# Re-pacing the GpSimd queue's dispatch scatters and expert-output sends in the expert phase, with two more expert turns unrolled statically

A Trainium2 kernel in raw Bass, reviewed for correctness before it was run.

## The reference

~~~python
import numpy as np
import jax
import jax.numpy as jnp
def _softmax(x, axis=-1):
    return jax.nn.softmax(x, axis=axis)
def _gelu(x):
    return jax.nn.gelu(x, approximate=True)
def _silu(x):
    return jax.nn.silu(x)
def _sigmoid(x):
    return jax.nn.sigmoid(x)
def _layernorm(x, axis=-1, eps=1e-05):
    m = jnp.mean(x, axis=axis, keepdims=True)
    v = jnp.var(x, axis=axis, keepdims=True)
    return (x - m) / jnp.sqrt(v + eps)
def _scatter_add(tgt, idx, src, axis=0):
    return tgt.at[idx].add(src)
def _segment_sum(src, seg, n):
    return jax.ops.segment_sum(src, seg, n)
kernel_name = 'mk_adaln_d1_jaxref_r8_ad3f20'
def setup_inputs(seed: int=0):
    np.random.seed(seed)
    _w = jnp.asarray
    def _L0_attn_setup():
        import jax, jax.numpy as jnp
        import numpy as np
        NUM_HEADS = 16
        LN_EPS = 1e-05
        key = jax.random.key(seed)
        ks = jax.random.split(key, 5)
        B, S, E = (4, 128, 128)
        x = jax.random.normal(ks[0], (B, S, E), dtype=jnp.float32)
        Wq = jax.random.normal(ks[1], (E, E), dtype=jnp.float32) * E ** (-0.5)
        Wk = jax.random.normal(ks[2], (E, E), dtype=jnp.float32) * E ** (-0.5)
        Wv = jax.random.normal(ks[3], (E, E), dtype=jnp.float32) * E ** (-0.5)
        Wo = jax.random.normal(ks[4], (E, E), dtype=jnp.float32) * E ** (-0.5)
        gamma = jnp.ones((E,), dtype=jnp.float32)
        beta = jnp.zeros((E,), dtype=jnp.float32)
        return {'x': x, 'Wq': Wq, 'Wk': Wk, 'Wv': Wv, 'Wo': Wo, 'gamma': gamma, 'beta': beta}
    _L0_attn_in = _L0_attn_setup()
    def _L0_ffn_setup():
        import jax, jax.numpy as jnp
        import numpy as np
        E, K = (8, 2)
        key = jax.random.key(seed)
        ks = jax.random.split(key, 5)
        B, S, H, I = (2, 128, 128, 512)
        scale_h = 1.0 / np.sqrt(H)
        scale_i = 1.0 / np.sqrt(I)
        return {'hidden_states': jax.random.normal(ks[0], (B, S, H), jnp.float32), 'conf_w': jax.random.normal(ks[1], (E, H), jnp.float32) * 0.1 * scale_h, 'conf_b': jnp.zeros((E,), jnp.float32), 'gate_w': jax.random.normal(ks[2], (E, I, H), jnp.float32) * scale_h, 'up_w': jax.random.normal(ks[3], (E, I, H), jnp.float32) * scale_h, 'down_w': jax.random.normal(ks[4], (E, H, I), jnp.float32) * scale_i, 'wealth': jnp.ones((E,), jnp.float32)}
    _L0_ffn_in = _L0_ffn_setup()
    _L0_c = _w((lambda *s: np.random.randn(*s).astype(np.float32) * 0.05)(8, 128))
    _L0_wmod = _w((lambda *s: np.random.randn(*s).astype(np.float32) * 0.05)(128, 6 * 128) * 128 ** (-0.5))
    _d = {'L0_attn_x': _L0_attn_in['x'], 'L0_attn_Wq': _L0_attn_in['Wq'], 'L0_attn_Wk': _L0_attn_in['Wk'], 'L0_attn_Wv': _L0_attn_in['Wv'], 'L0_attn_Wo': _L0_attn_in['Wo'], 'L0_attn_gamma': _L0_attn_in['gamma'], 'L0_attn_beta': _L0_attn_in['beta'], 'L0_ffn_conf_w': _L0_ffn_in['conf_w'], 'L0_ffn_conf_b': _L0_ffn_in['conf_b'], 'L0_ffn_gate_w': _L0_ffn_in['gate_w'], 'L0_ffn_up_w': _L0_ffn_in['up_w'], 'L0_ffn_down_w': _L0_ffn_in['down_w'], 'L0_ffn_wealth': _L0_ffn_in['wealth'], 'L0_c': _L0_c, 'L0_wmod': _L0_wmod}
    _x0 = _d['L0_attn_x']
    _d['L0_attn_x'] = jax.random.normal(jax.random.fold_in(jax.random.key(seed), 1), (8, 512, 128), dtype=_x0.dtype)
    del _x0
    return _d
def reference(L0_attn_x, L0_attn_Wq, L0_attn_Wk, L0_attn_Wv, L0_attn_Wo, L0_attn_gamma, L0_attn_beta, L0_ffn_conf_w, L0_ffn_conf_b, L0_ffn_gate_w, L0_ffn_up_w, L0_ffn_down_w, L0_ffn_wealth, L0_c, L0_wmod):
    def _L0_attn_ref(x, Wq, Wk, Wv, Wo, gamma, beta):
        import jax, jax.numpy as jnp
        import numpy as np
        NUM_HEADS = 16
        LN_EPS = 1e-05
        B, S, E = x.shape
        H = NUM_HEADS
        D = E // H
        scale = 1.0 / D ** 0.5
        q = x @ Wq.T
        k = x @ Wk.T * scale
        v = x @ Wv.T
        qh = q.reshape(B, S, H, D)
        kh = k.reshape(B, S, H, D)
        qk = jnp.einsum('bthd,bshd->bhts', qh, kh)
        causal = jnp.tril(jnp.ones((S, S), dtype=bool))
        qk = jnp.where(causal, qk, -jnp.inf)
        attn = jax.nn.softmax(qk, axis=-1)
        vh = v.reshape(B, S, D, H)
        qkv = jnp.einsum('bsdh,bhts->bthd', vh, attn)
        qkv = qkv.reshape(B, S, E)
        mu = jnp.mean(qkv, axis=-1, keepdims=True)
        var = jnp.mean(jnp.square(qkv - mu), axis=-1, keepdims=True)
        ln = (qkv - mu) * jax.lax.rsqrt(var + LN_EPS) * gamma + beta
        return ln @ Wo.T
    def _L0_ffn_ref(hidden_states, conf_w, conf_b, gate_w, up_w, down_w, wealth):
        import jax, jax.numpy as jnp
        import numpy as np
        E, K = (8, 2)
        x = hidden_states
        confidences = jax.nn.sigmoid(jnp.einsum('bsh,eh->bse', x, conf_w) + conf_b)
        bids = confidences * wealth
        top_bids, selected_experts = jax.lax.top_k(bids, K)
        sorted_bids = -jnp.sort(-bids, axis=-1)
        payments = jnp.broadcast_to(sorted_bids[..., K:K + 1], top_bids.shape)
        routing_weights = jax.nn.softmax(top_bids, axis=-1)
        combine = jnp.sum(jax.nn.one_hot(selected_experts, E, dtype=x.dtype) * routing_weights[..., None], axis=2)
        def ffn(gw, uw, dw):
            g = jnp.einsum('bsh,ih->bsi', x, gw)
            u = jnp.einsum('bsh,ih->bsi', x, uw)
            return jnp.einsum('bsi,hi->bsh', jax.nn.silu(g) * u, dw)
        expert_out = jax.vmap(ffn)(gate_w, up_w, down_w)
        output = jnp.einsum('ebsh,bse->bsh', expert_out, combine)
        return output
    x = L0_attn_x
    mod = (_silu(L0_c) @ L0_wmod).reshape(L0_c.shape[0], 6, 1, -1)
    sa, ca, ga, sb, cb, gb = (mod[:, 0], mod[:, 1], mod[:, 2], mod[:, 3], mod[:, 4], mod[:, 5])
    ga = (2 * (ga >= 0) - 1) * jnp.maximum(jnp.abs(ga), 0.25)
    gb = (2 * (gb >= 0) - 1) * jnp.maximum(jnp.abs(gb), 0.25)
    h = _layernorm(x, axis=-1) * (1 + ca) + sa
    x = x + ga * _L0_attn_ref(h, L0_attn_Wq, L0_attn_Wk, L0_attn_Wv, L0_attn_Wo, L0_attn_gamma, L0_attn_beta)
    h = _layernorm(x, axis=-1) * (1 + cb) + sb
    x = x + gb * _L0_ffn_ref(h, L0_ffn_conf_w, L0_ffn_conf_b, L0_ffn_gate_w, L0_ffn_up_w, L0_ffn_down_w, L0_ffn_wealth)
    return x
_drawn_inputs = setup_inputs
def setup_inputs(seed=0):
    import zlib
    import numpy as np
    out = dict(_drawn_inputs(seed))
    spreads = {'L0_attn_gamma': (1.0, 0.2),
     'L0_attn_beta': (0.0, 0.33),
     'L0_ffn_conf_b': (0.0, 0.1),
     'L0_ffn_wealth': (1.0, 0.2)}
    factors = {}
    for name, (base, spread) in spreads.items():
        noise = np.random.default_rng([zlib.crc32(name.encode()), seed]).standard_normal(out[name].shape)
        drawn = base * np.exp(spread * noise) if base else spread * noise
        out[name] = jnp.asarray(drawn.astype(out[name].dtype))
    for name, factor in factors.items():
        out[name] = (out[name] * factor).astype(out[name].dtype)
    return out
~~~

## The kernel before

This version passed the check below.

Parts that the change does not touch are left out, as marked.

~~~python
from contextlib import ExitStack
import concourse.bass as bass
from concourse import mybir
ALU = mybir.AluOpType
ACT = mybir.ActivationFunctionType
AX = mybir.AxisListType
F32 = mybir.dt.float32
BF16 = mybir.dt.bfloat16
I32 = mybir.dt.int32
P = 128
B = 8
S = 512
E = 128
H = 16
D = E // H
TB = S // P
G = 4
J = H // G
NT = B * TB
PARTS = 3
MPARTS = 2
KROWS = D * PARTS * PARTS
KALL = MPARTS + KROWS
TRIO = 3
KMASK = KALL + -(-P // TRIO)
SPAN = 50
FAINT = -24
PAT = 64
STEPS = B * G
SOFTMAX_SCALE = float(D) ** -0.5
EPS = 1e-5
BIG = -1.0e30
NAT = 11
UNITS = 10
NBANKS, TBANKS = 4, 2
CHUNKS = (0, 1, 3, 2)
NX = 8
FF = 512
FC = FF // P
REGION = B * S + P
ROW = 132
TOK = B * S
FTILES = (2 * TOK) // P + NX - 1
PAIR = 2 * TB
YROWS = 2 * TOK + 2 * NX * P + TB
XROWS = NX * REGION + NX * P
U = 6
TURNS = -(-FTILES // U)
LAST = FTILES - U * (TURNS - 1)
LINKS = 27
HEAD = 5
FULL_B = 5
N1 = U * HEAD
N2 = FTILES - N1
HEAD_ALL = HEAD + 2
N_ALL = U * HEAD_ALL
Y = 2 * U
assert N1 * P <= 2 * S * FULL_B - NX * (P - 1)
C_TOK, C_E0, C_W0, C_W1 = 128, 129, 130, 131
def nat_blocks(k):
    if k < 4:
        return [(0, k, 3, 512)]
    if k < 8:
        return [(0, k - 4, 2, 384)]
    if k < 10:
        return [(0, 2 * (k - 8), 1, 256), (256, 2 * (k - 8) + 1, 1, 256)]
    return [(P * j, j, 0, P) for j in range(J)]
def exp_blocks(u):
    if u < J:
        return [(0, u, 0)]
    if u < 2 * J:
        return [(0, u - J, 1), (384, u - J, 3)]
    return [(0, 2 * (u - 2 * J), 2), (256, 2 * (u - 2 * J) + 1, 2)]
def probs_block(sb):
    return {0: (0, 512, J), 1: (512 * J, 512, 2 * J), 3: (512 * J + 384, 512, 2 * J), 2: (1024 * J, 256, UNITS)}[sb]
def freed_by(unit, units, banks):
    return banks if unit >= banks else units - max(u for u in range(units) if u % banks == unit) + unit
def adaln_attention_moe(nc, x, cT, wmod, wqT, wkT, wvT, woT, gamma, beta,
                        confT, conf_b, wealth, gateT, upT, downT, out):
    qd = nc.dram_tensor("q_parts_dram", [B * H, PARTS, D, S], BF16, kind="Internal").ap()
    kd = nc.dram_tensor("k_parts_dram", [B * H, D, PARTS, S], BF16, kind="Internal").ap()
    xd = nc.dram_tensor("dispatched", [XROWS, ROW], F32, kind="Internal").ap()
    yd = nc.dram_tensor("expert_out", [YROWS, E], F32, kind="Internal").ap()
    with ExitStack() as ctx:
        def sb(name, shape, dt=F32):
            return ctx.enter_context(nc.sbuf_tensor(name, shape, dt))
        sems = {}
        def sem(name):
            sems[name] = ctx.enter_context(nc.semaphore(name))
            return sems[name]
        psN = ctx.enter_context(nc.psum_tensor("psN", [P, NBANKS, 512], F32))
        psT = ctx.enter_context(nc.psum_tensor("psT", [P, TBANKS, 512], F32))
        psO = ctx.enter_context(nc.psum_tensor("psO", [P, 512], F32))
        psM = ctx.enter_context(nc.psum_tensor("psM", [P, 512], F32))
        xall = sb("xall", [P, B, TB, E])
        qst_all = sb("qst_all", [P, G, J, S], BF16)
        kst_all = sb("kst_all", [P, G, J, S], BF16)
        qst = [qst_all[:, g] for g in range(G)]
        kst = [kst_all[:, g] for g in range(G)]
        probs = sb("probs", [P, 2, UNITS * 512])
        vaug = sb("vaug", [P, TB, H, 32])
        vtmp = sb("vtmp", [P, TB, H, D])
        qparts = sb("qparts", [P, PARTS, S], BF16)
        kparts = sb("kparts", [P, PARTS, S], BF16)
        qres = sb("qres", [P, S])
        kres = sb("kres", [P, S])
        hT = sb("hT", [P, S])
        xn = sb("xn", [P, TB, E])
        oT = sb("oT", [P, S])
        on = sb("on", [P, TB, E])
        onn = sb("onn", [P, TB, E])
        lnT = sb("lnT", [P, S])
        proj = sb("proj", [P, TB, E])
        rec = sb("rec", [P, TB, J])
        negm = sb("negm", [P, 2, J, TB])
        mparts = sb("mparts", [P, MPARTS, J, TB], BF16)
        mrow = sb("mrow", [MPARTS * J * TB, P], BF16)
        st = sb("st", [P, TB, 6])
        mv = sb("mv", [P, B, TB, 2])
        vare = sb("vare", [P, B, TB])
        rstd = sb("rstd", [P, B, TB])
        shiftX = sb("shiftX", [P, B, TB])
        stO = sb("stO", [P, TB, 6])
        mvO = sb("mvO", [P, TB, 2])
        vareO = sb("vareO", [P, TB])
        rstdO = sb("rstdO", [P, TB])
        shift2, shiftO = (sb(n, [P, TB]) for n in ("shift2", "shiftO"))
        neghalf = sb("neghalf", [P, B, TB])
        identf = sb("identf", [P, P])
        identb = sb("identb", [P, P], BF16)
# ... lines 131 to 166 left out
        en = sb("en", [P, TB, NX])
        bids, masked_b, t2, t3, first, second, both = (
            sb(n, [P, TB, NX]) for n in ("bids", "masked_b", "t2", "t3", "first", "second", "both"))
        taken = sb("taken", [P, TB + 1, NX])
        tok = sb("tok", [P, NT])
# ... lines 172 to 206 left out
        xg_in = [sem(f"xg_in{i}") for i in range(U)]
        xgT_full, xgT_ready, ew_ready, g_full, u_full, sg_ready, hh_ready = (
            sem("xgT_full"), sem("xgT_ready"), sem("ew_ready"), sem("g_full"), sem("u_full"), sem("sg_ready"),
            sem("hh_ready"))
        y_full, dsc_chain, y_ready = sem("y_full"), sem("dsc_chain"), sem("y_ready")
        y_out = [sem(f"y_out{i}") for i in range(Y)]
        yp_in = [sem(f"yp_in{i}") for i in range(B)]
# ... lines 214 to 232 left out
        nat_full, nat_done = sem("nat_full"), sem("nat_done")
        m_chain, m_parts, mT_full, m_row = sem("m_chain"), sem("m_parts"), sem("mT_full"), sem("m_row")
        m_in = [sem(f"m_in{g}") for g in range(G)]
        t_full, exp_done = sem("t_full"), sem("exp_done")
        pv_done, oT_ready, og_full, og_rec, og_done = (
            sem("pv_done"), sem("oT_ready"), sem("og_full"), sem("og_rec"), sem("og_done"))
        so_chain, rso_chain, rso_ready, onn_ready = sem("so_chain"), sem("rso_chain"), sem("rso_ready"), sem("onn_ready")
        lnT_full, lnT_ready, wo_full, proj_ready, x1_ready = (
            sem("lnT_full"), sem("lnT_ready"), sem("wo_full"), sem("proj_ready"), sem("x1_ready"))
        out_done = sem("out_done")
        banks = [psN[:, i] for i in range(NBANKS)] + [psT[:, i] for i in range(TBANKS)]
        psG, psU, psX = banks[0:2], banks[2:4], banks[5][:, 0:P]
        psY = psO[:, 0:E]
        psF = banks[0:4]
        abs8, clamp8, sign8 = (probs[0:B, 1, i * 4 * E:(i + 1) * 4 * E].rearrange("p (i e) -> p i e", i=4)
                               for i in range(3))
        wm = probs[:, 0, 0:6 * E]
        rowsel = down_w[0:B, NX - 2:NX].rearrange("p e c f -> p (e c f)").rearrange("p (b t) -> p b t", b=B)
        space_p = [probs[:, 1, :], 0]
        space_w = [probs[:, 0, :], 0]
        space_k = [kst_all[:].rearrange("p g j s -> p (g j s)").bitcast(F32), 0]
        space_x = [xn[:].rearrange("p n e -> p (n e)"), 0]
        space_q = [qst_all[:].rearrange("p g j s -> p (g j s)").bitcast(F32), 0]
        def carve(space, *shape):
            n = 1
            for d in shape:
                n *= d
            v = space[0][:, space[1]:space[1] + n]
            space[1] += n
            if len(shape) == 1:
                return v
            names = "abc"[:len(shape)]
            return v.rearrange("p (" + " ".join(names) + ") -> p " + " ".join(names),
                               **dict(zip(names, shape)))
        sg, hh = ([carve(space_p, FF) for _ in range(2)] for _ in range(2))
        ew = [carve(space_w, 2, FF) for _ in range(2)]
        xgT = [carve(space_p, P) for _ in range(2)]
        passed_by, tile_used, tile_row, tile_e = (carve(space_x, n) for n in (N2 * NX, N2, N2, FTILES))
        over_thr = passed_by[:, 0:NX * NT].rearrange("p (e i) -> p e i", e=NX)
        xg = [carve(space_k, ROW) for _ in range(U)]
        ysb = [carve(space_k, E) for _ in range(Y)]
        padrows = carve(space_q, 2 * NX, ROW)
        rows_last = carve(space_k, TB, ROW)
        def h_bank(b):
            return psT[:, 0] if isinstance(b, int) and b == B - 2 else psM
        def k_bank(b):
            return psT[:, 0] if isinstance(b, int) and b == 0 else psM
        mod_bank = psT[0:B, 1]
        def rows_of(b):
            return rows_last if b == B - 1 else rows[b % 2]
        yp = [probs[:, b // 4, b % 4 * 2 * TB * E:(b % 4 + 1) * 2 * TB * E].rearrange("p (k n e) -> p k n e", k=2, n=TB)
              for b in range(B)]
        def slots_of(b):
            return slots_last if b == B - 1 else slots[b % 2]
        def dispatched_before(eng, b):
            for i in range(2):
                eng.wait_ge(dispatched[i], 16 * 2 * TB * len(range(i, b, 2)))
        passed = {e: sem(f"passed_{e}") for e in ("sp", "pe", "dve", "pool")}
        def hold(name, eng, s, value):
            eng.wait_ge(s, value)
            if not isinstance(value, int):
                eng.sem_inc(passed[name], 1)
        def step_at(b, g, n):
            return b + (g + n) // G, (g + n) % G
        def has_earlier(b):
            return not (isinstance(b, int) and b == 0)
        def there(b, g, n):
            return not isinstance(b, int) or 0 <= G * b + g + n < STEPS
        def has_batch(b):
            return not isinstance(b, int) or 0 <= b < B
        EARLY = 4
        FILL_LOAD, FILL_UNIT, FILL_MAX = 12, 4, 12
        LATER = {0: 4, 1: 5, 2: 6, 4: 7}
        SCATTERS = ((3, 0), (3, 4), (3, 8), (0, 3), (0, 9), (1, 2), (1, 9), (2, 4))
        IN_LAST = sum(g == G - 1 for g, _ in SCATTERS)
        IN_TAIL = (1, 3, 5, 7, 9)
        NEXT_TAIL = (12, 13, 14, 15, 16, 17, 18, 19)
        LAST_TAIL = (19, 20, 21, 21, 22, 23, 24, 25)
        NO_SEND = (13, 15, 17, 19, 21, 23, 25)
        TWO_SENDS = (26, 28, 30, 32, 34, 36, 38)
        def all_steps(step):
            for s in range(STEPS):
                step(s // G, s % G)
        def y_at(i, u):
            if isinstance(i, int) and i < HEAD_ALL:
                return (U * i + u) % Y, (U * i + u) // Y
            return u, i + (len(range(u, N_ALL, Y)) - HEAD_ALL)
        def pairs_in(eng, first):
            for u in range(Y):
                sent = len(range(u, N_ALL, Y))
                if u < U:
                    sent += TURNS - HEAD_ALL - (u >= LAST)
                eng.wait_ge(y_out[u], 16 * sent)
            for b in range(first, B, 2):
                eng.dma_start(yp[b].rearrange("p k n e -> p (k n e)"),
                              yd[b * P * PAIR:(b + 1) * P * PAIR, :].rearrange("(p r) e -> p (r e)", r=PAIR)
                              ).then_inc(yp_in[b], 16)
        block = ctx.enter_context(nc.Block())
        @block.sync
        def _(sp):
            def x_load(b):
                sp.dma_start(xall[:, b], x[b].rearrange("(n p) e -> p n e", p=P)).then_inc(x_in[b], 16)
            def max_zero(g):
                sp.dma_start(qst[g][0:MPARTS].rearrange("p j (n t) -> p (j n) t", t=P),
                             zero_b[0:MPARTS].unsqueeze(1).broadcast_to([MPARTS, J * TB, P])).then_inc(st_in[g], 16)
            sp.dma_start(cs[:], cT).then_inc(c_in, 16)
            x_load(0)
            sp.dma_start(wm, wmod).then_inc(wm_in, 16)
            for dst, src in ((wq, wqT), (wk, wkT), (wv, wvT), (wo, woT)):
                sp.dma_start(dst[:], src).then_inc(w_in, 16)
            sp.dma_start(gam[:], gamma).then_inc(w_in, 16)
            sp.dma_start(bet[:], beta).then_inc(w_in, 16)
            sp.wait_ge(zeroed, 5)
            sp.wait_ge(ones_set, 1)
            sp.dma_start(kst_all[0:MPARTS].rearrange("p g j (n t) -> p (g j n) t", t=P),
                         ones_b[:].unsqueeze(1).broadcast_to([MPARTS, H * TB, P])).then_inc(ones_in, 16)
            for g in range(G):
                max_zero(g)
            x_load(1)
            sp.dma_start(conf_w[:], confT).then_inc(fc_in, 16)
            sp.dma_start(confb[:], conf_b).then_inc(fc_in, 16)
            sp.dma_start(wealth_bc[:], wealth.broadcast_to([P, NX])).then_inc(fc_in, 16)
            for b in range(2, 4):
                x_load(b)
            def q_out(b, i, ready):
                sp.wait_ge(ready, b + 1)
                sp.dma_start(qd[b * H:(b + 1) * H, i], qparts[:, i, :]).then_inc(qk_out, 16)
            def k_out(b, i, ready):
                sp.wait_ge(ready, b + 1)
                sp.dma_start(kd[b * H:(b + 1) * H, :, i].rearrange("h d t -> (h d) t"), kparts[:, i, :]).then_inc(qk_out, 16)
            def stacks_in(b, g):
                max_zero(g)
                parts_in(b, g)
            def parts_in(b, g):
                heads = slice(b * H + g * J, b * H + (g + 1) * J)
                q_rows = qd[heads].rearrange("j a d t -> (a d) j t")
                k_rows = kd[heads].rearrange("j d b t -> (d b) j t")
                for i in range(PARTS):
                    sp.dma_start(qst[g][MPARTS + i:KALL:PARTS], q_rows).then_inc(st_in[g], 16)
                    sp.dma_start(kst[g][MPARTS + i * D * PARTS:MPARTS + (i + 1) * D * PARTS], k_rows).then_inc(st_in[g], 16)
            def max_rows(b, g):
                hold("sp", sp, m_row, 4 * b + g + 1)
                for a in range(MPARTS):
                    sp.dma_start(qst[g][a:a + 1].rearrange("p j (n t) -> p (j n) t", t=P),
                                 mrow[a * J * TB:(a + 1) * J * TB, :]).then_inc(m_in[g], 16)
            def step(b, g):
                if there(b, g, -1) and there(b, g, 3):
                    if g == 1:
                        hold("sp", sp, qk_out, 96 * (b + 2))
                    hold("sp", sp, t_full, UNITS * (4 * b + g))
                    stacks_in(*step_at(b, g, 3))
                if there(b, g, 1):
                    max_rows(*step_at(b, g, 1))
                if g == 0 and has_batch(b + 1):
                    for i in range(PARTS):
# ... lines 388 to 428 left out
            for j in range(N1):
                tile_in(*divmod(j, U))
                if N1 - 7 <= j < N1 - 3:
                    pads_out_of(2 * (j - N1 + 7))
# ... lines 433 to 436 left out
            for j in range(N1, N_ALL):
                tile_in(*divmod(j, U))
            with sp.Fori(HEAD_ALL, TURNS - 1) as i:
                for u in range(U):
                    tile_in(i, u)
# ... lines 442 to 449 left out
        def _(pe):
# ... lines 451 to 546 left out
            def experts(b):
                if h_bank(b) is psM:
                    take((z_ready, b + 1))
                else:
                    pe.wait_ge(h2T_ready, b + 1)
                pe.matmul(h_bank(b)[:, 0:TB * NX], onesrow[:], confb[:].unsqueeze(1).broadcast_to([1, TB, NX]),
# ... lines 553 to 557 left out
            def rank(b):
                if h_bank(b) is psM:
                    take((r_chain, LINKS * b + 21))
                else:
                    pe.wait_ge(z_ready, b + 1)
                pe.wait_ge(taken_chain, 5 * b + 6)
# ... lines 564 to 823 left out
            L = B - 1
# ... lines 825 to 852 left out
            def gate_up(i, u):
                j, par = U * i + u, u % 2
                pe.wait_ge(xgT_ready, j + 1)
                if isinstance(i, int) and j == 0:
                    pe.wait_ge(ew_first, 1)
                else:
                    pe.wait_ge(ew_ready, j)
                if not (isinstance(i, int) and j < 2):
                    pe.wait_ge(hh_ready, j - 1)
                for half, bank, full in ((0, psG, g_full), (1, psU, u_full)):
                    for c in range(FC):
                        mm = pe.matmul(bank[par][:, c * P:(c + 1) * P], ew[par][:, half, c * P:(c + 1) * P], xgT[par],
                                       start=True, stop=True)
                    mm.then_inc(full, 1)
            def down(i, u):
# ... lines 868 to 870 left out
                if not (isinstance(i, int) and j == 0):
                    pe.wait_ge(y_ready, j)
                for c in range(FC):
                    mm = pe.matmul(psY, hh[par][:, c * P:(c + 1) * P], down_w[:, bass.ds(e, 1), c, :],
                                   start=(c == 0), stop=(c == FC - 1))
                mm.then_inc(y_full, 1)
            def at(i, u):
                return i + u // U, u % U
            def turn(i, last=False):
                for u in range(LAST if last else U):
                    if not (last and u == LAST - 1):
                        turn_in(*at(i, u + 1))
# ... lines 883 to 887 left out
            for j in range(N1):
                turn_in(*divmod(j + 1, U))
                gate_up(*divmod(j, U))
                between(j)
                if j > 0:
                    down(*divmod(j - 1, U))
            pe.wait_ge(tiles_ready, 2)
            for i in range(HEAD, HEAD_ALL):
                turn(i)
            with pe.Fori(HEAD_ALL, TURNS - 1) as i:
                turn(i)
            turn(TURNS - 1, last=True)
            down(TURNS - 1, LAST - 1)
        @block.scalar
        def _(act):
# ... lines 903 to 952 left out
            def place_v(b):
                act.wait_ge(v_tmp, b + 1)
                if isinstance(b, int) and b == 0:
                    act.wait_ge(vaug_set, 2)
                else:
                    act.wait_ge(pv_done, 16 * b)
                nc.scalar.activation(vaug[:, :, :, 0:D], vtmp[:], ACT.Copy).then_inc(v_ready, 1)
            def keep_max(b, g):
                act.wait_ge(mT_full, 4 * b + g + 1)
                s = 4 * b + g
                if not (isinstance(b, int) and s == 0):
                    pb, pg = (b, g - 1) if g else (b - 1, G - 1)
                    act.wait_ge(m_in[pg], 16 * MPARTS * (pb + 1))
                nc.scalar.activation(mrow[:], psM[:].bitcast(BF16)[0:MPARTS * J * TB, 0:P], ACT.Copy).then_inc(m_row, 1)
# ... lines 967 to 989 left out
            def keep_z(b):
                act.wait_ge(z_full, b + 1)
                if has_earlier(b):
                    act.wait_ge(r_chain, LINKS * (b - 1) + 1 if isinstance(b, int) else LINKS * b)
                nc.scalar.activation(en[:].rearrange("p n e -> p (n e)"), h_bank(b)[:, 0:TB * NX], ACT.Exp, scale=-1.0
                                     ).then_inc(z_ready, 1)
# ... lines 996 to 1127 left out
            L = B - 1
# ... lines 1129 to 1145 left out
            def keep_weights(i, u):
                j, par = U * i + u, u % 2
                e = act.value_load(tile_w_i[0:1, bass.ds(j, 1)], min_val=0, max_val=NX - 1)
                if not (isinstance(i, int) and j < 2):
                    act.wait_ge(u_full, j - 1)
                nc.scalar.activation(ew[par][:].rearrange("p k f -> p (k f)"),
                                     gu_w[:, bass.ds(e, 1)].rearrange("p o k f -> p (o k f)"), ACT.Copy).then_inc(ew_ready, 1)
            def silu(i, u):
                j, par = U * i + u, u % 2
                act.wait_ge(g_full, j + 1)
                if not (isinstance(i, int) and j < 2):
                    act.wait_ge(hh_ready, j - 1)
                nc.scalar.activation(sg[par], psG[par], ACT.Silu).then_inc(sg_ready, 1)
            def at(i, u):
                return i + u // U, u % U
            def turn(i, last=False):
                for u in range(LAST if last else U):
                    if not (last and u == LAST - 1):
                        keep_weights(*at(i, u + 1))
# ... lines 1165 to 1168 left out
            for j in range(N1):
                if j == N1 - 1:
                    act.wait_ge(tiles_ready, 2)
                keep_weights(*divmod(j + 1, U))
                silu(*divmod(j, U))
                between(j)
            for i in range(HEAD, HEAD_ALL):
                turn(i)
            with act.Fori(HEAD_ALL, TURNS - 1) as i:
                turn(i)
            turn(TURNS - 1, last=True)
# ... lines 1180 to 1187 left out
        def _(dve):
            V = nc.vector
# ... lines 1190 to 1271 left out
            def over(ap, shape):
                return ap.unsqueeze(2).broadcast_to(shape)
            grid = [P, TB, NX]
            def route(b, i):
                def done(n):
                    hold("dve", dve, r_chain, LINKS * b + n)
                def last(ins):
                    ins.then_inc(r_chain, 1)
                slot = h_bank(b)[:, 0:TB * NX].rearrange("p (n e) -> p n e", n=TB)
                if i == 0:
                    hold("dve", dve, z_ready, b + 1)
# ... lines 1283 to 1286 left out
                if i == 2:
                    done(2)
                    last(V.tensor_tensor(bids[:], t3[:], wealth_bc[:].unsqueeze(1).broadcast_to(grid), ALU.mult))
                for at, src, pick, best, rk in ((3, bids, first, best1, rank1), (9, masked_b, second, best2, rank2)):
                    if i == at:
                        done(at)
# ... lines 1293 to 1305 left out
                if i == 8:
                    done(8)
                    last(V.scalar_tensor_tensor(out=masked_b[:], in0=first[:], scalar=BIG, in1=bids[:],
                                                op0=ALU.mult, op1=ALU.add))
                if i == 14:
                    done(14)
                    last(V.tensor_tensor(both[:], first[:], second[:], ALU.add))
                if i == 15:
                    done(15)
# ... lines 1315 to 1323 left out
                if i == 19:
                    hold("dve", dve, slot_full, b + 1)
                    last(V.tensor_tensor(t2[:], first[:], slot, ALU.mult))
                if i == 20:
                    last(V.tensor_tensor(t3[:], second[:], slot, ALU.mult))
                if i == 21:
                    done(19)
# ... lines 1331 to 1556 left out
            def head_shares():
# ... lines 1558 to 1560 left out
                link(V.tensor_tensor(own, own, nfull[:], ALU.min))
            def table(js, n, first):
                w = js.stop - js.start
                wide = [P, w, NX]
# ... lines 1565 to 1569 left out
                link(V.tensor_reduce(used, v, axis=AX.X, op=ALU.add))
                if first is None:
                    link(V.tensor_tensor(used, jv[:, 0:w], used, ALU.subtract))
                else:
                    link(V.scalar_tensor_tensor(out=used, in0=jv[:, 0:w], scalar=first, in1=used, op0=ALU.add,
                                                op1=ALU.subtract))
                link(V.tensor_scalar(row, tile_e[:, js], float(REGION), None, ALU.mult))
# ... lines 1577 to 1634 left out
            L = B - 1
# ... lines 1636 to 1687 left out
            def keep_tile(i, u):
                j, par = U * i + u, u % 2
                dve.wait_ge(xgT_full, j + 1)
                if not (isinstance(i, int) and j < 2):
                    dve.wait_ge(u_full, j - 1)
                V.tensor_copy(xgT[par], psX).then_inc(xgT_ready, 1)
            def multiply(i, u):
                j, par = U * i + u, u % 2
                dve.wait_ge(sg_ready, j + 1)
                dve.wait_ge(u_full, j + 1)
                if not (isinstance(i, int) and j < 2):
                    dve.wait_ge(y_full, j - 1)
# ... lines 1700 to 1717 left out
            def weigh(i, u):
                j = U * i + u
                dve.wait_ge(y_full, j + 1)
                dve.wait_ge(dsc_chain, 5 * j + 5)
                V.tensor_scalar(ysb[y_at(i, u)[0]], psY, dsc[u][:, 3:4], None, ALU.mult).then_inc(y_ready, 1)
            def at(i, u):
                return i + u // U, u % U
            def turn(i, last=False):
                for u in range(LAST if last else U):
                    if not (last and u == LAST - 1):
                        keep_tile(*at(i, u + 1))
# ... lines 1729 to 1732 left out
            for j in range(N1):
                keep_tile(*divmod(j + 1, U))
                ahead(j)
                multiply(*divmod(j, U))
                behind(j)
                if j > 0:
                    weigh(*divmod(j - 1, U))
                weights(*divmod(j, U))
            for i in range(HEAD, HEAD_ALL):
                turn(i)
            with dve.Fori(HEAD_ALL, TURNS - 1) as i:
                turn(i)
            turn(TURNS - 1, last=True)
# ... lines 1746 to 1754 left out
        def _(pool):
# ... lines 1756 to 1767 left out
            def pattern(t, fills, done):
                off = KALL - PAT
                for i, fill in enumerate(fills):
                    gp.affine_select(out=t[PAT:P], in_=t[PAT:P], compare_op=ALU.not_equal, fill=fill, base=TRIO * off - i,
                                     pattern=[[1, P]], channel_multiplier=-TRIO).then_inc(pat_chain, 1)
# ... lines 1773 to 1778 left out
            def inv_std(m2, ve, rs, chain, ready):
                gp.tensor_scalar(ve, m2, EPS, None, ALU.add).then_inc(chain[0], 1)
                hold("pool", pool, *chain)
                n = neghalf[:, 0] if len(ve.shape) == 2 else neghalf[:, 0:ve.shape[1]]
                gp.tensor_tensor(rs, ve, n, ALU.pow).then_inc(ready, 1)
            def x_inv(batches, n):
# ... lines 1785 to 1817 left out
            def count(b):
# ... lines 1819 to 1825 left out
                for n in range(TB):
                    hold("pool", pool, taken_chain, 5 * b + 2 + n)
                    gp.tensor_tensor(taken[:, n + 1], taken[:, n], both[:, n], ALU.add).then_inc(taken_chain, 1)
            def scatter(b, i):
                n, k = divmod(i, 2)
                hold("pool", pool, r_chain, LINKS * (b + 1))
                gp.indirect_dma_start(xd[:, :], bass.IndirectOffsetOnAxis(ap=slots_of(b)[:, k, n:n + 1], axis=0),
                                      rows_of(b)[:, n, :], None).then_inc(dispatched[b % 2], 16)
            def scatter_at(b, g, unit):
                i = SCATTERS.index((g, unit))
                sent = b - 2 if g == 3 else b - 3
                if has_batch(sent):
                    if unit:
                        pool.wait_ge(exp_done, UNITS * (4 * b + g) + unit)
                    scatter(sent, i)
            def step(b, g):
                if g == 0:
                    if has_batch(b - 2):
                        h_scale(b - 2)
                    if has_batch(b + 1) and has_earlier(b):
                        low(b + 1, qres, qparts, q_mid, q_parts)
                    if has_batch(b - 2):
                        h_shift(b - 2)
                    scatter_at(b, g, 3)
                    if has_batch(b + 1):
                        low(b + 1, kres, kparts, k_mid, k_parts)
                    scatter_at(b, g, 9)
                elif g == 1:
                    scatter_at(b, g, 2)
                    if has_batch(b - 1):
                        o_inv(b - 1)
                    if has_batch(b - 2):
                        count(b - 2)
                    if b == 0:
                        x_inv(slice(2, B), 3)
                        x_shift(slice(2, B))
                    scatter_at(b, g, 9)
                elif g == 2:
                    scatter_at(b, g, 4)
                    if has_batch(b - 1):
                        add_attn(b - 1)
                elif g == 3:
                    scatter_at(b, g, 0)
                    scatter_at(b, g, 4)
                    if has_batch(b - 1):
                        h_inv(b - 1)
                    scatter_at(b, g, 8)
            x_inv(slice(0, 1), 1)
            pool.wait_ge(rs_ready, 1)
            gp.memset(kpat[PAT:P], -2.0 ** (FAINT + 2 * SPAN)).then_inc(pat_chain, 1)
            pool.wait_ge(pat_chain, 5)
            gp.affine_select(out=kpat[PAT:P], in_=kpat[PAT:P], compare_op=ALU.is_ge, fill=0.0, base=TRIO * (KALL - PAT) - TRIO,
                             pattern=[[1, P]], channel_multiplier=-TRIO).then_inc(pat_chain, 1)
            pool.wait_ge(pat_chain, 6)
            pattern(kpat, (-2.0 ** (FAINT - SPAN), -2.0 ** FAINT, -2.0 ** (FAINT + SPAN)), 6)
            gp.nop().then_inc(pat_ready, 1)
            gp.affine_select(out=rowsel, in_=rowsel, compare_op=ALU.not_equal, fill=1.0, base=0,
                             pattern=[[-1, B], [0, P]], channel_multiplier=1).then_inc(mod8_ready, 1)
            gp.memset(onesrow[:], 1.0).then_inc(f_const, 1)
            gp.memset(ones[:], 1.0).then_inc(f_zero, 1)
            pool.wait_ge(f_zero, 1)
            gp.affine_select(out=before_t[:], in_=ones[:], compare_op=ALU.is_ge, fill=0.0, base=-1,
                             pattern=[[1, P]], channel_multiplier=-1).then_inc(f_const, 1)
            low(0, qres, qparts, q_mid, q_parts)
            low(0, kres, kparts, k_mid, k_parts)
            gp.memset(vaug[:], 0.0).then_inc(vaug_set, 1)
            hold("pool", pool, vaug_set, 1)
            gp.memset(vaug[:, :, :, D:D + 1], 1.0).then_inc(vaug_set, 1)
            gp.iota(pri_i[:], pattern=[[-1, NX]], base=NX, channel_multiplier=0)
            gp.iota(base_i[:], pattern=[[REGION, NX]], base=0, channel_multiplier=0)
            gp.iota(thr_i[:], pattern=[[P, NT]], base=0, channel_multiplier=0)
            gp.iota(jv_i[:], pattern=[[1, FTILES]], base=0, channel_multiplier=0)
            gp.iota(part_i[:], pattern=[[0, 1]], base=0, channel_multiplier=1)
            gp.iota(tok_i[:].rearrange("p (b n) -> p b n", n=TB), pattern=[[P * PAIR, B], [1, TB]], base=0,
                    channel_multiplier=PAIR)
            gp.iota(padtok[:], pattern=[[P, 2 * NX]], base=2 * TOK, channel_multiplier=1).then_inc(f_const, 1)
            x_inv(slice(1, 2), 2)
            low(1, qres, qparts, q_mid, q_parts)
            all_steps(step)
            L = B - 1
            h_scale(L - 1)
            o_inv(L)
            h_shift(L - 1)
            def ahead(j):
                if j == 5:
                    h_inv(L)
                if j == 6:
                    h_scale(L)
                    h_shift(L)
                if j == 8:
                    count(L - 1)
                if j == 13:
                    count(L)
                for b, slots_taken, first in ((L - 2, IN_TAIL, IN_LAST), (L - 1, NEXT_TAIL, 0), (L, LAST_TAIL, 0)):
                    for i, slot in enumerate(slots_taken):
                        if slot == j:
                            scatter(b, first + i)
            def send(i, u):
                hold("pool", pool, y_ready, U * i + u + 1)
                r, _ = y_at(i, u)
                gp.indirect_dma_start(yd[:, :], bass.IndirectOffsetOnAxis(ap=dest[r][:, 0:1], axis=0),
                                      ysb[r], None).then_inc(y_out[r], 16)
            tiles_sent = 0
            for j in range(N_ALL):
                ahead(j)
                for _ in range(0 if j in NO_SEND else 2 if j in TWO_SENDS else 1):
                    send(*divmod(tiles_sent, U))
                    tiles_sent += 1
            with pool.Fori(HEAD_ALL, TURNS - 1) as i:
                for u in range(U):
                    send(i, u)
            for u in range(LAST):
                send(TURNS - 1, u)
            for b in range(B):
                pool.wait_ge(c2_chain, 2 * b + 2)
                gp.tensor_tensor(xall[:, b], xall[:, b], yp[b][:, 0], ALU.add).then_inc(fin_ready, 1)
def kernel(**inputs):
    import numpy as np
    import concourse.bacc as bacc
    from concourse import mybir as mb
    from concourse.bass_utils import run_bass_kernel_spmd as run
    a = {n: np.asarray(v) for n, v in inputs.items()}
    arrays = {
        "x": a["L0_attn_x"],
        "cT": a["L0_c"].T,
        "wmod": a["L0_wmod"],
        "wqT": a["L0_attn_Wq"].T,
        "wkT": a["L0_attn_Wk"].T,
        "wvT": a["L0_attn_Wv"].reshape(D, H, E).transpose(2, 1, 0).reshape(E, E),
        "woT": a["L0_attn_Wo"].T,
        "gamma": a["L0_attn_gamma"].reshape(E, 1),
        "beta": a["L0_attn_beta"].reshape(E, 1),
        "confT": a["L0_ffn_conf_w"].T,
        "conf_b": a["L0_ffn_conf_b"].reshape(1, NX),
        "wealth": a["L0_ffn_wealth"].reshape(1, NX),
        "gateT": a["L0_ffn_gate_w"].transpose(2, 0, 1),
        "upT": a["L0_ffn_up_w"].transpose(2, 0, 1),
        "downT": a["L0_ffn_down_w"].reshape(NX, E, FC, P).transpose(3, 0, 2, 1),
    }
    nc = bacc.Bacc("TRN2", target_bir_lowering=False, num_devices=1)
    feed, args = {}, []
    for name, v in arrays.items():
        v = np.ascontiguousarray(v)
        feed["in_" + name] = v
        args.append(nc.dram_tensor("in_" + name, v.shape, mb.dt.from_np(v.dtype), kind="ExternalInput").ap())
    out = nc.dram_tensor("out_0", (B, S, E), mb.dt.float32, kind="ExternalOutput").ap()
    adaln_attention_moe(nc, *args, out)
    r = run(nc, [feed], core_ids=[0])
    return r.results[0]["out_0"]
~~~

## The change

In the expert phase the GpSimd queue issues two kinds of indirect DMA: scatters of the last three batches' rows into `xd`, and sends of finished expert tiles into `yd`. The change replaces the hand-made per-tile send counts with named places inside each tile step. Each place is opened by a progress semaphore of the expert pipeline (`g_full`, `y_ready` or `u_full`) and takes either its listed scatter or the next send that is due. `HEAD_ALL` grows from 7 to 9, so 54 of the 71 tiles run unrolled with twelve output buffers and the dynamic loop keeps two turns.

~~~diff
--- before.py
+++ after.py
@@ -51,9 +51,9 @@
 HEAD = 5
 FULL_B = 5
 N1 = U * HEAD
 N2 = FTILES - N1
-HEAD_ALL = HEAD + 2
+HEAD_ALL = HEAD + 4
 N_ALL = U * HEAD_ALL
 Y = 2 * U
 assert N1 * P <= 2 * S * FULL_B - NX * (P - 1)
 C_TOK, C_E0, C_W0, C_W1 = 128, 129, 130, 131
@@ -304,13 +304,11 @@
         FILL_LOAD, FILL_UNIT, FILL_MAX = 12, 4, 12
         LATER = {0: 4, 1: 5, 2: 6, 4: 7}
         SCATTERS = ((3, 0), (3, 4), (3, 8), (0, 3), (0, 9), (1, 2), (1, 9), (2, 4))
         IN_LAST = sum(g == G - 1 for g, _ in SCATTERS)
-        IN_TAIL = (1, 3, 5, 7, 9)
-        NEXT_TAIL = (12, 13, 14, 15, 16, 17, 18, 19)
-        LAST_TAIL = (19, 20, 21, 21, 22, 23, 24, 25)
-        NO_SEND = (13, 15, 17, 19, 21, 23, 25)
-        TWO_SENDS = (26, 28, 30, 32, 34, 36, 38)
+        IN_TAIL = ((0, 1), (2, 1), (4, 1), (6, 1), (8, 1))
+        NEXT_TAIL = ((12, 0), (13, 0), (14, 0), (14, 1), (15, 0), (16, 0), (17, 0), (18, 0))
+        LAST_TAIL = ((18, 1), (19, 0), (20, 1), (21, 0), (22, 0), (23, 0), (24, 0), (24, 1))
         def all_steps(step):
             for s in range(STEPS):
                 step(s // G, s % G)
         def y_at(i, u):
@@ -1915,23 +1913,35 @@
                 if j == 8:
                     count(L - 1)
                 if j == 13:
                     count(L)
-                for b, slots_taken, first in ((L - 2, IN_TAIL, IN_LAST), (L - 1, NEXT_TAIL, 0), (L, LAST_TAIL, 0)):
-                    for i, slot in enumerate(slots_taken):
-                        if slot == j:
-                            scatter(b, first + i)
+            def scatter_or_send(j, place, tiles_sent):
+                for b, places, first in ((L - 2, IN_TAIL, IN_LAST), (L - 1, NEXT_TAIL, 0), (L, LAST_TAIL, 0)):
+                    if (j, place) in places:
+                        scatter(b, first + places.index((j, place)))
+                        return tiles_sent
+                if tiles_sent < j:
+                    send(*divmod(tiles_sent, U))
+                    return tiles_sent + 1
+                return tiles_sent
             def send(i, u):
                 hold("pool", pool, y_ready, U * i + u + 1)
                 r, _ = y_at(i, u)
                 gp.indirect_dma_start(yd[:, :], bass.IndirectOffsetOnAxis(ap=dest[r][:, 0:1], axis=0),
                                       ysb[r], None).then_inc(y_out[r], 16)
             tiles_sent = 0
             for j in range(N_ALL):
                 ahead(j)
-                for _ in range(0 if j in NO_SEND else 2 if j in TWO_SENDS else 1):
-                    send(*divmod(tiles_sent, U))
-                    tiles_sent += 1
+                if j % 2 == 1:
+                    pool.wait_ge(g_full, j + 1)
+                    tiles_sent = scatter_or_send(j, 0, tiles_sent)
+                else:
+                    if j > 0:
+                        pool.wait_ge(y_ready, j)
+                        tiles_sent = scatter_or_send(j, 0, tiles_sent)
+                    pool.wait_ge(u_full, j + 1)
+                    tiles_sent = scatter_or_send(j, 1, tiles_sent)
+            send(*divmod(tiles_sent, U))
             with pool.Fori(HEAD_ALL, TURNS - 1) as i:
                 for u in range(U):
                     send(i, u)
             for u in range(LAST):
~~~

## The check

The check is the build for the chip, then a run in the instruction-level simulator with its race detector on. The run must end, and the outputs must be finite and agree with the reference within bounds. The ways it can end:

A. it passes
B. a data race: two accesses to the same memory (SBUF, PSUM or DRAM) that nothing orders, a PSUM bank conflict among them
C. a semaphore race: a wait that different increments can meet, or an increment or clear that is not ordered with a wait and can change what the wait sees
D. deadlock or hang: instructions wait on each other for ever, whether the build finds the cycle, the simulator stops, or the run times out
E. NaN or inf turns up in an output or on the way
F. wrong values: finite, but they differ from the reference by more than the check allows
G. a read of memory that was never written or still holds another tile's data, or an access out of bounds
H. the build refuses the kernel: no space, an operand or instruction that the hardware rules do not allow, or a check of the builder such as low-precision accumulation
I. the chip stops the program with an error

## The review, before the run

**Constants.** `FTILES` = 71, `TURNS` = 12, `LAST` = 5, `HEAD_ALL` = 9, `N_ALL` = 54, `Y` = 12. Because 54 mod 12 = 6, static tiles 48..53 sit in slots 0..5. Loop tile 54+u then reuses slot u, as the old 42 did. In `y_at`, `len(range(u, N_ALL, Y))` is 5 for u < 6, so i = 9 gives use number 5, the next one. In `pairs_in`, slots 0..4 get 5+3 = 8 sends, slot 5 gets 7 and slots 6..11 get 4. The sum is 71, so the final `y_out` waits are exact.

**Every scatter is issued once.** Odd j offers place 0, even j > 0 offers places 0 and 1, and j = 0 offers only place 1. All 21 listed places exist and are distinct. `IN_TAIL` holds 5 entries with `first` = `IN_LAST` = 3, giving indices 3..7. The other two lists hold 8 each. The order batch 5, 6, 7 is kept, so the `dispatched` totals are unchanged.

**Every send is issued once.** Tracing `tiles_sent`:
- It is 11 after j = 11, 12 after 12, 13 after 16 and 14 after 20.
- It is 15 after 22 and still 15 after 24.
- It then gains one or two per step, reaches 42 at j = 42, and tracks j up to 53.
- The trailing `send(*divmod(tiles_sent, U))` issues tile 53, and the loop resumes at tile 54.

**Deadlock, the main risk.** Pool now waits on PE and DVE progress while DVE needs a free `ysb`/`dest` slot, that is, send(j-12) for tile j. The wait `y_ready >= j` means weigh(j-1), which needs at most send(j-13).
- At j = 24 that is send(11), with 15 already issued.
- At j = 26 it is send(13), with 16 issued.
- `g_full >= j+1` needs gate_up(j), hence `keep_tile(j)`, which follows weights(j-2) and so needs only send(j-14).
- `u_full >= j+1` at even j > 0 is already implied by `y_ready >= j`, because PE issues gate_up(j) before down(j-1). It matters only at j = 0.

**Pool work that others consume.** `h_inv(L)` at j = 5 now follows `y_ready >= 4` and `u_full >= 5`, where it used to follow `y_ready >= 5`. `h_scale`/`h_shift` at 6 and the two `count` calls at 8 and 13 likewise follow weaker conditions than before. None can newly block DVE or PE.

**Scatters that moved behind stronger waits.** The last one, (24, 1), needs `y_ready >= 24` and `u_full >= 25`; the old one needed only 19 sends. Tiles below `N1` = 30 should hold only rows of the first five batches, which the assert on `N1` checks are enough to fill them. Completed dispatch should therefore matter only from tile 30, and `gate_up(24)` does not need it. At (18, 1) the `r_chain` wait for batch 7 is reached with 13 sends out, so DVE can run to weights(24). Its routing should end well before that, since pads go out near tile 23.

**Least trusted place.** The left-out SP lines around `pads_out_of` deserve the least trust. If that call waited for all of `dispatched`, SP would stop before tile 24 and (24, 1) would never open. Pad rows and scattered rows are distinct and the general wait fits after the loop, so this is unlikely.

**Data ordering.** Each scatter still holds `r_chain` at `LINKS * (b + 1)`, which covers slots and rows. The early (0, 1) scatter follows `u_full >= 1`. That implies tile 0 was loaded, so it comes after the dispatch wait expected before that load. Each send still holds `y_ready` for its own tile. Pool's earlier `ahead` work keeps its own holds; the visible part of `count` waits on `taken_chain` per step.

**Semaphores.** In the code shown, `g_full` and `u_full` are raised only by PE and `y_ready` only by DVE, each in order. A new waiter adds no ambiguity. A `y_out[r]` has one send in flight at a time.

**Build and numerics.** `send` is defined before `scatter_or_send` is called. The removed names `NO_SEND` and `TWO_SENDS` appear nowhere else in the code shown. No arithmetic, shape or dtype changes.

Chances: A 85%, B 3%, C 2%, D 6%, E 0.5%, F 1%, G 0.5%, H 1.5%, I 0.5%.

Forecast: A.

## The result

The version passed the check. It also gave the right result on a Trainium2 chip.

## An earlier try

An earlier version of this change failed with a data race:

~~~text
RaceCondition: Single-core race (core 0)
WRITE(kst_all) without proper synchronization with prior op READ(kst_all) that updates y_out5 to 64, but this WRITE only waited on y_out5 >= 48. The prior op is SDMA packets on SWDGE queue 0 (qPoolDynamic) engines 0,1,2,3,4,5,6,7,8,9,10,11,12,13,14,15 (#105 on engine 0).
Prior Instruction I-15421 :  PL DMACopy out=[dt.float32@expert_out_set:[[128, 10244], [1, 128]]] in=[dt.float32@kst_all_set+1432:[[4096, 128], [1, 128]], dt.int32@dest5_set:[[1, 128], [1, 1]], R[Pool_last_index_15419]] queue=qPoolDynamic mode=Copy oob_is_err=True cce_op=AluOpType.bypass single_packet=False ant_dge_precooked=False  update:S[y_out5]+=16
Current Instruction I-14195 : DVE TensorScalarPtr wait:S[dsc_chain]>=R[DVE_tmp_14192] out=[dt.float32@kst_all_set+1432:[[4096, 128], [1, 128]]] in=[dt.float32@psO_set:[[512, 128], [1, 128]], dt.float32@dsc5_set+3:[[4, 128], [1, 1]]] op0=AluOpType.mult reverse0=False op1=AluOpType.bypass reverse1=False apply_transpose=False is_tensor_scalar_addr=False is_scalar_tensor_tensor=False is_tensor_tensor_scan=False negate_second_output=False  update:S[y_ready]++1
~~~

From that version to this one:

~~~diff
--- before.py
+++ after.py
@@ -46,19 +46,19 @@
 XROWS = NX * REGION + NX * P
 U = 6
 TURNS = -(-FTILES // U)
 LAST = FTILES - U * (TURNS - 1)
 LINKS = 27
 HEAD = 5
 FULL_B = 5
 N1 = U * HEAD
 N2 = FTILES - N1
-HEAD_ALL = HEAD + 3
+HEAD_ALL = HEAD + 4
 N_ALL = U * HEAD_ALL
 Y = 2 * U
 assert N1 * P <= 2 * S * FULL_B - NX * (P - 1)
 C_TOK, C_E0, C_W0, C_W1 = 128, 129, 130, 131
 def nat_blocks(k):
     if k < 4:
         return [(0, k, 3, 512)]
     if k < 8:
         return [(0, k - 4, 2, 384)]
~~~

## Which parts matter

Each of these was run through the same check:

- the change without its part at lines 55 to 55 (from `HEAD_ALL = HEAD + 2`) of the kernel before: deadlocked ("DeadlockException: Deadlock detected! / simulate(): machine quiescent with 7 timeline(s) still parked — deadlock: /   core 0 I-10558: parked on SemWait { wait: SyncWait { sync_type: semaphore, id: 136, ant_name: Some("g_full"), wait_mode: sem_ge_reg, wait_value: None, wait_reg: Some("Activation_tmp_10535") }, receive_overhead_ns: 4 }")
- the change without its part at lines 308 to 312 (from `IN_TAIL = (1, 3, 5, 7, 9)`) of the kernel before: deadlocked ("DeadlockException: Deadlock detected! / simulate(): machine quiescent with 5 timeline(s) still parked — deadlock: /   core 0 I-11085: parked on SemWait { wait: SyncWait { sync_type: semaphore, id: 136, ant_name: Some("g_full"), wait_mode: sem_ge_imm, wait_value: Some(30), wait_reg: None }, receive_overhead_ns: 4 }")

## Why

**Slot numbering where the static part meets the loop decides the size.** For a plain-integer turn below `HEAD_ALL`, `y_at` returns `(U * i + u) % Y, (U * i + u) // Y`. Otherwise it returns `u, i + (len(range(u, N_ALL, Y)) - HEAD_ALL)`. The static DVE code calls `weigh(*divmod(j - 1, U))` at step j, so it runs one tile behind. By the same lag, the first loop trip weighs the last static tile, `N_ALL - 1`. The rest of `turn` is left out, so that is inferred. Pool sends the same tile statically, with `send(*divmod(tiles_sent, U))`. Both engines must name one slot.

- With `HEAD_ALL` = 9, tile 53 is slot 53 % 12 = 5, use 53 // 12 = 4. The loop form gives slot 5, use 8 + (5 - 9) = 4, so they agree.
- With 8, tile 47 is slot 11 for Pool. The loop form gives DVE slot 5, use 7 + (4 - 8) = 3, and the `weigh` shown holds no wait on `y_out`.

The earlier try used 8, and its message fits this slot. The write "only waited on y_out5 >= 48", while the send that raises `y_out5` to 64 is the fourth on slot 5 (tiles 5, 17, 29, 41), so tile 41. The register operand in the write's wait places it in the loop. The agreement needs `N_ALL` % 12 = 6, hence an odd `HEAD_ALL`: 7 and 9 satisfy it, 8 does not.

**The static part must be long enough for the sends to catch up.** `if tiles_sent < j:` sends at most one tile per place, and the 21 scatters take places first. Counted out, `tiles_sent` is 11 after step 11, 15 after step 24 and 16 after step 25. It then gains three per two steps: 39 after step 40, 40 after step 41 and 42 after step 42. From there it equals j. With 54 steps it ends at 53, the one tail send issues tile 53, and the Pool loop starts at tile 54.

With the old `HEAD_ALL` = 7 there are 42 steps. The count ends at 40, the tail sends tile 40, the loop starts at tile 42, and tile 41 is never sent. Slot 5 then has three sends (tiles 5, 17, 29). After tile 41, its next tile in DVE order is 47, whose use number is 7 + (4 - 7) = 4, so it needs 64. In Pool's code the next slot-5 send is `send` of tile 47, behind `y_ready` >= 48, which `weigh` of tile 47 raises. DVE therefore waits for Pool, and Pool for DVE. That run deadlocked. The reported Activation wait on `g_full` with a register value agrees, but the DVE wait itself is in left-out lines.

Size 8 would pass this count (47 after step 47) but fails on slots. From `HEAD` = 5 upward, nine is the smallest size that satisfies both.

**Every scatter must be issued before Pool waits on work that needs it.** With the old lists, `if (j, place) in places` compares a pair with integers and never matches, so none of the 21 scatters is issued. That run parked on `g_full` >= 30, which is tile 29. In PE's code `turn_in(*divmod(j + 1, U))` for tile 30 stands before `gate_up` of tile 29. Tile 30 is the first past `N1`, where full dispatch should be required; that wait is left out. In the passing version the last scatter, place (24, 1), stands behind `y_ready` >= 24 and `u_full` >= 25, besides its own `r_chain` wait. A scatter at place (29, 0) or later should close a cycle (not run).

**Pool's new waits keep slack over the twelve buffers.** At place (24, 0), `y_ready` >= 24 needs `weigh` of tile 23, hence at most the send of tile 11, and fifteen sends have been issued. A scatter run long enough to use up that slack should deadlock (not run).

**Not settled.** The body of `weights`, the rest of `turn`, and the exact dispatch waits are not visible. No run tests other scatter places, and nothing shows whether the pacing is faster.

## On a chip

This version also gave the right result on a Trainium2 chip, but DMA timing can vary between runs, and one right run does not cover every timing. The Trainium skill's SBUF page says DMAs issued from the GpSimd queue can be held up while VectorE runs a 2-port perf mode, which would move the scatters and sends in time. That the ordering then still holds rests on the code's semaphore waits and the clean race detector.

## The review in hindsight

The forecast was right. The step that decided it was the send trace: "It then gains one or two per step, reaches 42 at j = 42, and tracks j up to 53." That number is one of the two reasons for the new size, because the old 42 steps end with tile 41 unsent. The review stopped short of saying so.

The slot check is right but incomplete. "Because 54 mod 12 = 6, static tiles 48..53 sit in slots 0..5. Loop tile 54+u then reuses slot u" gives the residue that matters, but the conclusion drawn from it is about tiles that belong to the loop. With `N_ALL` = 48 the residue is 0, and that conclusion would still hold: tile 48+u takes slot u at use 4, and the `y_out` totals still sum to 71. Yet 48 raced. The test missing was the last static tile named through the register form of `y_at`, suggested by `weigh(*divmod(j - 1, U))` running one tile behind.

The least-trusted place was chosen elsewhere, the `pads_out_of` lines. The run in which none of the 21 scatters is issued removes that worry: a waiter reached `g_full` >= 30, so tiles through 28 went ahead without them. That run also fits the review's claim that completed dispatch matters only from tile 30.

## What to carry to other kernels

When the unrolled part before a dynamic loop changes length, evaluate the buffer index of the last unrolled item both ways, as the static code names it and as a software-pipelined loop trip names it; a length that is right for the loop's own items can still race. When sends are issued only if a place is free, count how many are still owed at the end of the unrolled part before trusting a fixed tail. When a queue begins to wait on its consumers' progress, find the first consumer step that needs work still queued behind that wait.
